# A change to a kernel

A Trainium2 kernel in Tile for eight cores. Each change is traced through the code before it is run; then its result is given, and at the end why.

## The inputs

From the reference program:

~~~python
kernel_name = 'mk_macaron_d1_jaxref_r8_aa2826'
_drawn_inputs = setup_float32
def setup_float32(seed: int=0):
    np.random.seed(seed)
    _w = jnp.asarray
    def _L0_attn_setup():
        import jax, jax.numpy as jnp
        import numpy as np
        from math import sqrt
        ROPE_BASE = 6000.0
        def _rope_tables(seq_len, rope_dim, dtype):
            inv_freq = 1.0 / ROPE_BASE ** (jnp.arange(0, rope_dim, 2, dtype=jnp.float32) / rope_dim)
            t = jnp.arange(seq_len, dtype=jnp.float32)
            freqs = jnp.outer(t, inv_freq)
            emb = jnp.concatenate([freqs, freqs], axis=-1)
            return (jnp.cos(emb).astype(dtype), jnp.sin(emb).astype(dtype))
        def _rotate_half(x):
            x1, x2 = jnp.split(x, 2, axis=-1)
            return jnp.concatenate([-x2, x1], axis=-1)
        key = jax.random.key(0)
        k1, k2, k3 = jax.random.split(key, 3)
        B, S, D = (2, 256, 128)
        H, DK = (16, 64)
        x = jax.random.normal(k1, (B, S, D), dtype=jnp.float32)
        W_qkv = jax.random.normal(k2, (3, H, DK, D), dtype=jnp.float32) * 0.02
        W_o = jax.random.normal(k3, (D, H * DK), dtype=jnp.float32) * 0.02
        return {'x': x, 'W_qkv': W_qkv, 'W_o': W_o}
    _L0_attn_in = _L0_attn_setup()
    def _L0_ffn_setup():
        import jax, jax.numpy as jnp
        import numpy as np
        B, S, D, H, DOUT, E, K = (4, 256, 128, 128, 128, 8, 2)
        key = jax.random.key(0)
        k1, k2, k3, k4 = jax.random.split(key, 4)
        x = jax.random.normal(k1, (B, S, D), dtype=jnp.float32)
        Wr = jax.random.normal(k2, (D, E), dtype=jnp.float32) * 0.02
        Wi = jax.random.normal(k3, (E, D, H), dtype=jnp.float32) * 0.02
        Wo = jax.random.normal(k4, (E, H, DOUT), dtype=jnp.float32) * 0.02
        return {'x': x, 'Wr': Wr, 'Wi': Wi, 'Wo': Wo}
    _L0_ffn_in = _L0_ffn_setup()
    _d = {'L0_attn_x': _L0_attn_in['x'], 'L0_attn_W_qkv': _L0_attn_in['W_qkv'], 'L0_attn_W_o': _L0_attn_in['W_o'], 'L0_ffn_Wr': _L0_ffn_in['Wr'], 'L0_ffn_Wi': _L0_ffn_in['Wi'], 'L0_ffn_Wo': _L0_ffn_in['Wo']}
    _x0 = _d['L0_attn_x']
    _d['L0_attn_x'] = jax.random.normal(jax.random.fold_in(jax.random.key(0), 1), (16, 512, 128), dtype=_x0.dtype)
    del _x0
    return _d
def setup_float32(seed=0):
    import zlib
    import numpy as np
    out = dict(_drawn_inputs(seed))
    spreads = {}
    factors = {'L0_attn_W_qkv': 3.395,
     'L0_attn_W_o': 3.444,
     'L0_ffn_Wr': 5.525,
     'L0_ffn_Wi': 4.832,
     'L0_ffn_Wo': 4.82}
    for name, (base, spread) in spreads.items():
        noise = np.random.default_rng([zlib.crc32(name.encode()), seed]).standard_normal(out[name].shape)
        drawn = base * np.exp(spread * noise) if base else spread * noise
        out[name] = jnp.asarray(drawn.astype(out[name].dtype))
    for name, factor in factors.items():
        out[name] = (out[name] * factor).astype(out[name].dtype)
    return out
def setup_inputs():
    return {k: jnp.asarray(v).astype(jnp.bfloat16) for k, v in setup_float32(0).items()}
~~~

## The kernel

This version passes the check below. Parts that the changes do not touch are left out, as marked.

~~~python
import ml_dtypes
import numpy as np
import concourse.bass as bass
import concourse.tile as tile
from concourse import mybir
BF = mybir.dt.bfloat16
F32 = mybir.dt.float32
ACTF = mybir.ActivationFunctionType
ALU = mybir.AluOpType
AX = mybir.AxisListType
S = 512
D = 128
H = 16
DK = 64
E = 8
B = 2
NU = 4
UT = 256
ROPE_BASE = 6000.0
HP = {'OMq', 'OT', 'LTx', 'OM', 'OTq', 'LTs'}
W = (9,1,1,1,1,8,2,3)
SAFE = 1.0e-25
ENG = mybir.EngineType
KEEP = (1,0,0,0)
KEEPQ = (0, 0)
def input_shard_spec():
    return {"L0_attn_x": (("core_a", "core_b", "hbm"), None, None)}
def _rope_table():
    rope_dim = DK // 2
# ... lines 30 to 32 left out
    emb = np.concatenate([freqs, freqs], axis=-1)
    cos, sin = np.cos(emb).T, np.sin(emb).T.copy()
    sin[: rope_dim // 2] *= -1.0
    cos4, sin4 = np.tile(cos, (4, 1)), np.tile(sin, (4, 1))
    tab = np.zeros((128, 2, 2, UT), ml_dtypes.bfloat16)
    for hf in range(2):
        tab[:, hf, 0] = cos4[:, hf * UT : (hf + 1) * UT]
        tab[:, hf, 1] = sin4[:, hf * UT : (hf + 1) * UT]
    return tab.reshape(128, 4 * UT)
class K:
    def __init__(self, tc, ins, outs):
        self.tc, self.nc, self.ins, self.out = tc, tc.nc, ins, outs[0]
    def run(self):
        tc, nc = self.tc, self.nc
        nc.scalar.preload_act_table_set("natural_log_exp_and_others")
        with (
            tc.sbuf_pool(name="per", bufs=1) as per,
            tc.sbuf_pool(name="wk", bufs=2) as wk,
            tc.tile_pool(name="dr", bufs=1, space=bass.MemoryType.DRAM) as dr,
            tc.psum_pool(name="ps", bufs=2) as ps,
        ):
            self.per, self.wk, self.ps, self.dr = per, wk, ps, dr
            every = per.tile([128, NU, 8, 2 * D], BF, name="every")
            self.every = every
            self.flags = per.tile([128, 8, 1], F32, name="flags")
            with tc.collective(
                replica_groups=[list(range(8))],
                shared_outs=[every[:], self.flags[:]],
                sems=NU + 2,
            ) as cc:
                self.cc = cc
                self.loads()
                self.prologue()
                sched = self.schedule()
                n = 0
                while n < 40:
                    k = 2 if n < 12 else 1
                    if k == 2:
                        self.Aquad(n // 8, n % 8)
                    elif n < 24:
                        self.Apair(n // 8, n % 8)
                    else:
                        self.Aq(n // 8 - 3, n % 8)
                    for i in range(n, n + k):
                        for f, *a in sched.get(i, []):
                            if f.__name__ in HP:
                                with tc.high_priority():
                                    f(*a)
                            else:
                                f(*a)
                    n += k
                self.flushA()
                self.guard()
                with tc.high_priority():
                    self.OTq(1, 1)
                    self.OMq(1)
                    self.F2h(7, 1)
                    c = self.ctx["F2", 7]
                    self.ffn_router(c)
                self.products(self.ctx["F2", 4], 1, big=True, act=8)
                self.ffn_sum(self.ctx["F2", 4], 0, 2, "o")
                self.send(2)
                self.products(self.ctx["F2", 6], 0, big=True, act=8)
                self.ffn_sum(self.ctx["F2", 6], 0, 1, "o")
                self.sendq(0)
                with tc.high_priority():
                    self.products(c, 0, big=False, act=0)
                    self.ffn_sum(c, 0, 1)
                    self.sendq(1)
                for u in range(3):
                    cc.wait_inc(cc.sems[u], 16, acquire=[every[:, u]])
                for t in range(2):
                    cc.wait_inc(cc.sems[3 + t], 16, acquire=[every[:, 3, :, t * D : (t + 1) * D]])
            self.store()
            self.fallback()
    def store(self):
        nc = self.nc
        for u in range(NU):
            b, hf = u // 2, u % 2
            for t in range(2):
                dst = self.out.rearrange("(r b) (h t p) d -> b h t p r d", b=B, h=2, t=2)[b, hf, t]
                nc.sync.dma_start(out=dst, in_=self.every[:, u, :, t * D : (t + 1) * D])
    def guard(self):
        nc, wk = self.nc, self.wk
        rcs = self.rcs[:].rearrange("p u m a b -> p (u m a b)")
        chk = wk.tile([128, 128], F32, name="chk", bufs=1)
        ok = wk.tile([128, 1], F32, name="ok", bufs=1)
        self.okc = wk.tile([128, 1], F32, name="okc", bufs=1)
        ones = self.per.tile([128, 128], F32, name="ones")
        nc.gpsimd.memset(ones[:], 1.0)
        nc.vector.tensor_scalar(chk[:], rcs, SAFE, None, ALU.is_ge)
        nc.vector.scalar_tensor_tensor(chk[:], rcs, 1.0 / SAFE, chk[:], ALU.is_le, ALU.mult)
        nc.vector.tensor_reduce(ok[:], chk[:], axis=AX.X, op=ALU.min)
        p = self.ps.tile([128, 1], F32, name="ok_p", tag="o", bufs=2)
        nc.tensor.matmul(p[:], ones[:], ok[:], start=True, stop=True)
        nc.vector.tensor_copy(self.okc[:], p[:])
        self.cc.remote_dma_broadcast_einops(
            self.flags[:], self.okc[:], remote_sem=self.cc.sems[NU + 1], repeat="R p f -> S p R f"
        )
        self.cc.wait_inc(self.cc.sems[NU + 1], 16, acquire=[self.flags[:]])
        tot = wk.tile([128, 1], F32, name="tot", bufs=1)
        nc.vector.reduce_sum(tot[:], self.flags[:].rearrange("p r o -> p (r o)"), axis=AX.X)
        self.toti = wk.tile([128, 1], mybir.dt.int32, name="toti", bufs=1)
        nc.vector.tensor_copy(self.toti[:], tot[:])
    def fallback(self):
        nc, tc = self.nc, self.tc
        n_ok = nc.values_load(self.toti[0:1, 0:1], min_val=0, max_val=1024)
        with tc.If(n_ok < 1024):
            for u in range(NU):
                self.LTs(u)
                self.LTx(u)
                for g in range(4):
                    self.QKa(u, g)
                    self.QKn(u, g)
                if u % 2 == 1:
                    for v in (u - 1, u):
                        self.ats[v] = self.wk.tile([128, 2, H, DK], BF, name="at", bufs=3)
                        for h in range(H):
                            for qt in range(2):
                                self.attend(v, h, qt)
                        for k in range(4):
                            self.OT(v, k)
                        self.OM(v)
            with tc.collective(
                replica_groups=[list(range(8))], shared_outs=[self.every[:]], sems=NU
            ) as cc:
                self.cc = cc
                for u in range(NU):
                    self.F2h(2 * u, 2)
                    c = self.ctx["F2", 2 * u]
                    self.ffn_router(c)
                    for t in range(2):
                        self.products(c, t, big=False)
                    self.ffn_sum(c, 0, 2)
                    self.send(u)
                for u in range(NU):
                    cc.wait_inc(cc.sems[u], 16, acquire=[self.every[:, u]])
            self.store()
    def attend(self, u, h, qt):
        nc, wk = self.nc, self.wk
        b, nk = u // 2, 2 * (u % 2) + qt + 1
        i, j = h // 4, (h % 4) * 32
        s = self.s_ps([128, 4, 128], name="f_p")
        for kt in range(nk):
            for src in (self.rot, self.nop):
                nc.tensor.matmul(
                    s[:, kt],
                    src[u][j : j + 32, i, 0, qt * 128 : qt * 128 + 128],
# ... lines 181 to 185 left out
        sf = wk.tile([128, 4, 128], F32, name="sf", tag="yprod1", bufs=2)
        nc.scalar.activation(sf[:, 0:nk], s[:, 0:nk], ACTF.Copy, scale=0.125)
        nc.gpsimd.affine_select(
            sf[:, nk - 1], sf[:, nk - 1], [[-1, 128]], ALU.is_ge, -3.0e38, base=0, channel_multiplier=1
        )
        mx = wk.tile([128, 1], F32, name="fmx", bufs=2)
        nc.vector.tensor_reduce(
            mx[:], sf[:, 0:nk].rearrange("p a b -> p (a b)"), axis=AX.X, op=ALU.max
        )
        nc.vector.tensor_scalar(mx[:], mx[:], -1.0, None, ALU.mult)
        pe = wk.tile([128, 4, 128], BF, name="pe", tag="yprod2", bufs=8)
        nc.scalar.activation(pe[:, 0:nk], sf[:, 0:nk], ACTF.Exp, bias=mx[:])
        tp = self.w_ps([128, 4, 128], BF, name="ft_p")
        for kt in range(nk):
            nc.tensor.transpose(tp[:, kt], pe[:, kt], self.ident[:])
        pT = wk.tile([128, 4, 128], BF, name="pT", tag="yprod2", bufs=8)
        nc.vector.tensor_copy(pT[:, 0:nk], tp[:, 0:nk])
        o = self.ps.tile([128, DK + 1], F32, name="fo_p", tag="o", bufs=2)
        for kt in range(nk):
            nc.tensor.matmul(
                o[:], pT[:, kt], self.V[2 * b + kt // 2][:, kt % 2, h], start=kt == 0, stop=kt == nk - 1
            )
        rc = wk.tile([128, 1], F32, name="frc", bufs=2)
        nc.vector.reciprocal(rc[:], o[:, DK : DK + 1])
        nc.vector.tensor_scalar(self.ats[u][:, qt, h], o[:, 0:DK], rc[:], None, ALU.mult)
    def prologue(self):
        self.ctx = {}
        with self.tc.manual_schedule(engines={ENG.PE, ENG.Activation, ENG.DVE}):
            self.head()
    def head(self):
        nc, wk = self.nc, self.wk
        self.warm(W[0])
        xin = self.x[:].rearrange("p b t d -> p (b t) d")
        xTb = self.per.tile([128, 8, D], BF, name="xTb1")
        g = self.per.tile([128, 8, E], F32, name="g8")
        st = wk.tile([128, 8, 6], F32, name="bnst")
        mv = wk.tile([128, 8, 2], F32, name="bnmv")
        rs = self.per.tile([128, 8], F32, name="rs8")
        c = dict(nt=8, xin=xin, xTb=xTb, g=g, prods={}, xo=[x[:] for x in self.x1])
        self.ctx["F1"] = c
        cb = [None, None]
        def xt(b):
            p = self.w_ps([128, 4, D], BF, name="xT_p")
            for t in range(4 * b, 4 * b + 4):
                nc.tensor.transpose(p[:, t - 4 * b], xin[:, t], self.ident[:])
                nc.vector.bn_stats(st[:, t], xin[:, t])
            nc.scalar.copy(xTb[:, 4 * b : 4 * b + 4], p[:])
            for t in range(4 * b, 4 * b + 4):
                nc.vector.bn_aggr(mv[:, t], st[:, t])
        def logits(b):
            lp = self.ps.tile([128, 4, E], F32, name="lg_p", tag="o", bufs=2)
            for t in range(4 * b, 4 * b + 4):
                nc.tensor.matmul(lp[:, t - 4 * b], xTb[:, t], self.wrh[:], start=True, stop=False)
                nc.tensor.matmul(lp[:, t - 4 * b], xTb[:, t], self.wrl[:], start=False, stop=True)
            r = rs[:, 4 * b : 4 * b + 4]
            nc.scalar.activation(r, mv[:, 4 * b : 4 * b + 4, 1], ACTF.Ln, bias=self.eps[:])
            nc.scalar.activation(r, r, ACTF.Exp, scale=-0.5)
            lg = wk.tile([128, 4, E], F32, name="lg4")
            nc.vector.tensor_copy(lg[:], lp[:])
            cb[b] = dict(nt=4, lg=lg, rs=r, gout=g[:, 4 * b : 4 * b + 4])
        xt(0)
        self.weights_router()
        self.warm(W[1])
        logits(0)
        p = self.s_ps([128, E, D], name="wiT_p")
        wiT = self.per.tile([128, E, D], BF, name="wiT")
        for e in range(E):
            nc.tensor.matmul(p[:, e], self.wi[:, e], self.cent[:], start=True, stop=True)
        nc.scalar.copy(wiT[:, 0:4], p[:, 0:4])
        nc.scalar.copy(wiT[:, 4:8], p[:, 4:8])
        self.ffn_router(cb[0])
        xt(1)
        self.warm(W[2])
        self.wall = self.per.tile([128, E, D], BF, name="wall")
        q = self.s_ps([128, E, D], name="wall_p")
        for e in range(E):
            nc.tensor.matmul(q[:, e], wiT[:, e], self.wo[:, e], start=True, stop=True)
        nc.scalar.copy(self.wall[:, 0:4], q[:, 0:4])
        nc.scalar.copy(self.wall[:, 4:8], q[:, 4:8])
        self.warm(W[3])
        wq0 = self.transpose8(self.wq_raw[0], "wq_p")
        self.products(c, 0, big=True)
        self.products(c, 1, big=True, act=4)
        self.weights_qk(0, wq0)
        self.weights_qk(1)
        logits(1)
        self.warm(W[4])
        self.ffn_sum(c, 0, 2)
        self.warm(W[5])
        self.LTs(0)
        self.LTx(0)
        self.warm(W[6])
        self.QKa(0, 0, big=True)
        self.QKn(0, 0)
        self.weights_v()
        self.warm(W[7])
        self.ffn_router(cb[1])
        self.VV(0, 0)
        self.VV(0, 1)
    def schedule(self):
        QKa, QKn, V, relay = self.QKa, self.QKn, self.VV, self.relayout
        OT, OM, LTs, LTx = self.OT, self.OM, self.LTs, self.LTx
        c1 = self.ctx["F1"]
        d = {}
        def at(n, *steps):
            d.setdefault(n, []).extend(steps)
        def qk(u, g):
            QKa(u, g)
            QKn(u, g)
        def f1g(t):
            self.gated(c1, t)
            self.gated(c1, t + 1)
        def f1s1(t):
            self.ffn_sum(c1, t, 2)
        def f1s(t):
            self.ffn_sum2(c1, t, 2)
        def f2r(t0):
            self.ffn_router(self.ctx["F2", t0])
        def f2p(t0, t, act=0):
            self.products(self.ctx["F2", t0], t, big=False, act=act)
        def f2s(t0, t, n=2):
            self.ffn_sum(self.ctx["F2", t0], t, n)
        send, sendq = self.send, self.sendq
        F2h = self.F2h
        def f1p():
            self.products(c1, 2, big=False)
            self.products(c1, 3, big=False, act=4)
        at(0, (f1p,), (qk, 0, 1), (qk, 0, 2), (f1s1, 2), (LTs, 1), (self.bcast_gates, c1, 4))
        at(1, (qk, 0, 3), (LTx, 1))
# ... lines 315 to 325 left out
        at(12, (qk, 3, 0), (OT, 0, 0), (OT, 0, 1))
        at(13, (qk, 3, 1), (relay, 3, 0), (V, 3, 0))
        at(14, (qk, 3, 2), (V, 3, 1), (OT, 0, 2), (OT, 0, 3))
        at(15, (qk, 3, 3), (relay, 3, 1), (OM, 0))
        at(17, (OT, 1, 0), (OT, 1, 1))
        at(18, (OT, 1, 2), (OT, 1, 3), (OM, 1))
        at(19, (F2h, 0, 4))
        at(20, (f2r, 0))
        at(21, (f2p, 0, 0, 4))
        at(22, (f2p, 0, 1, 4))
        at(23, (f2s, 0, 0), (f2p, 0, 2, 4))
        at(24, (send, 0), (OT, 2, 0), (OT, 2, 1))
        at(25, (OT, 2, 2), (OT, 2, 3), (f2p, 0, 3, 4))
        at(26, (OM, 2))
        at(27, (f2s, 0, 2), (send, 1))
        at(32, (self.OTq, 0, 0))
        at(33, (self.OTq, 0, 1), (self.OMq, 0))
        at(34, (F2h, 4, 2))
        at(35, (f2r, 4))
        at(35, (F2h, 6, 1))
        at(36, (f2r, 6))
        at(36, (f2p, 4, 0))
        at(38, (self.OTq, 1, 0))
        return d
    def F2h(self, t0, nt):
        nc, wk = self.nc, self.wk
        xin = self.x2a[:, t0 : t0 + nt]
        p = self.w_ps([128, nt, D], name="xTf_p")
        for t in range(nt):
            nc.tensor.transpose(p[:, t], xin[:, t], self.identf[:])
        xTb = wk.tile([128, 4, D], BF, name="xTb")
        xTf = wk.tile([128, 4, D], F32, name="xTf")
        nc.scalar.copy(xTf[:, 0:nt], p[:])
        if nt == 1:
            nc.vector.tensor_copy(xTb[:, 0:nt], p[:])
        else:
            nc.gpsimd.tensor_copy(xTb[:, 0:nt], xTf[:, 0:nt])
        lp = self.w_ps([128, nt, E], name="lg_p")
        for t in range(nt):
            nc.tensor.matmul(lp[:, t], xTf[:, t], self.wrf[:], start=True, stop=True)
        mv, rs = self.stats([xin[:, t] for t in range(nt)], nt)
        lg = wk.tile([128, nt, E], F32, name=f"lg{nt}")
        nc.vector.tensor_copy(lg[:], lp[:])
        self.ctx["F2", t0] = dict(nt=nt, xin=xin, xTb=xTb, lg=lg, prods={}, rs=rs, t0=t0)
    def w_ps(self, shape, dt=F32, name="w"):
        return self.ps.tile(shape, dt, name=name, tag="w", bufs=2)
    def s_ps(self, shape, dt=F32, name="sb"):
        return self.ps.tile(shape, dt, name=name, tag="s", bufs=2)
    def loads(self):
        nc, per, ins = self.nc, self.per, self.ins
        self.x = per.tile([128, B, 4, D], BF, name="x")
        xin = ins["L0_attn_x"].rearrange("b (t p) d -> p b t d", p=128)
        nc.sync.dma_start(out=self.x[:, 0], in_=xin[:, 0])
        self.wr = per.tile([128, E], BF, name="wr")
        nc.sync.dma_start(out=self.wr[:], in_=ins["L0_ffn_Wr"][:, :])
        nc.sync.dma_start(out=self.x[:, 1], in_=xin[:, 1])
        self.wi = per.tile([128, E, D], BF, name="wi")
        nc.scalar.dma_start(out=self.wi[:], in_=ins["L0_ffn_Wi"].rearrange("e d h -> d e h"))
        self.wo = per.tile([128, E, D], BF, name="wo")
        nc.scalar.dma_start(out=self.wo[:], in_=ins["L0_ffn_Wo"].rearrange("e h d -> h e d"))
        self.wq_raw = [self.wk.tile([128, 8, D], BF, name="wq_raw", tag="xg", bufs=4) for _ in range(3)]
        wq = ins["L0_attn_W_qkv"].rearrange("q h (pl j) d -> (h pl) q j d", j=8)
        for q in range(2):
            nc.sync.dma_start(out=self.wq_raw[q][:], in_=wq[:, q])
        tab = nc.inline_tensor(_rope_table(), "rope_c")
        self.tab = per.tile([128, 2, 2, UT], BF, name="tab")
        nc.sync.dma_start(out=self.tab[:].rearrange("p a b c -> p (a b c)"), in_=tab[:, :])
        nc.sync.dma_start(out=self.wq_raw[2][:], in_=wq[:, 2])
        self.wout_raw = per.tile([128, 8, D], BF, name="wout_raw")
        nc.sync.dma_start(
            out=self.wout_raw[:], in_=ins["L0_attn_W_o"].rearrange("d (c k) -> d c k", c=8)
        )
        self.identf = per.tile([128, 128], F32, name="identf")
        nc.gpsimd.memset(self.identf[:], 1.0)
        nc.gpsimd.affine_select(
            self.identf[:], self.identf[:], [[1, 128]], ALU.is_equal, 0.0, base=0, channel_multiplier=-1
        )
        self.zero = per.tile([128, 512], BF, name="zero")
        nc.vector.memset(self.zero[:], 0.0)
        self.wm = self.ps.tile([128, 512], F32, name="warm_p", tag="o", bufs=2)
        self.ident = per.tile([128, 128], BF, name="ident")
        nc.vector.tensor_copy(self.ident[:], self.identf[:])
        self.cent = per.tile([128, 128], BF, name="cent")
        nc.vector.tensor_scalar(self.cent[:], self.identf[:], 1.0 / 128.0, None, ALU.subtract)
        self.x1 = [per.tile([128, 2, D], F32, name=f"x1_{u}") for u in range(NU)]
        self.x2a = per.tile([128, 2 * NU, D], F32, name="x2a")
        self.x2 = [self.x2a[:, 2 * u : 2 * u + 2] for u in range(NU)]
        self.resa = per.tile([128, 2 * NU, D], BF, name="resa")
        self.rcs = per.tile([128, NU, 8, 2, 2], F32, name="rcs")
        self.eps = per.tile([128, 1], F32, name="eps")
        nc.vector.memset(self.eps[:], 1e-5)
        self.rep = per.tile([128, 8, 8], F32, name="rep")
        nc.gpsimd.memset(self.rep[:], 3.0e38)
        self.rot, self.nop = {}, {}
        self.F = [per.tile([128, 8, 2, UT], BF, name=f"F{u}") for u in range(NU)]
        self.Z = [
            [self.dr.tile([2, 128, 2, 2 * UT], BF, name=f"Z{u}_{k}") for k in range(2)]
            for u in range(NU)
        ]
        self.V = [per.tile([128, 2, H, DK + 1], BF, name=f"V{u}") for u in range(NU)]
        for u in range(NU):
            nc.gpsimd.memset(self.V[u][:, :, :, DK : DK + 1], 1.0)
        self.xT, self.xh, self.ats, self.aT, self.res, self.pend = {}, {}, {}, {}, {}, []
        self.prevA = None
    def warm(self, n):
        for _ in range(n):
            self.nc.tensor.matmul(
                self.wm[:], self.zero[:, 0:128], self.zero[:], start=True, stop=True
            )
    def transpose8(self, src3, name):
        p = self.w_ps([128, 8, 128], BF, name=name)
        for i in range(8):
            self.nc.tensor.transpose(p[:, i], src3[:, i], self.ident[:])
        return p
    def weights_router(self):
        nc, per = self.nc, self.per
        p = self.w_ps([128, E], name="wr_p")
        nc.tensor.matmul(p[:], self.cent[:], self.wr[:], start=True, stop=True)
        self.wrf = per.tile([128, E], F32, name="wrf")
        nc.vector.tensor_copy(self.wrf[:], p[:])
        self.wrh = per.tile([128, E], BF, name="wrh")
        nc.vector.tensor_copy(self.wrh[:], self.wrf[:])
        self.wrl = per.tile([128, E], BF, name="wrl")
        nc.vector.tensor_tensor(self.wrl[:], self.wrf[:], self.wrh[:], ALU.subtract)
    def weights_qk(self, q, p=None):
        nc, per = self.nc, self.per
# ... lines 452 to 455 left out
        w = per.tile([128, 2, H * 32], BF, name=f"wQ{q}")
        pv = p[:].rearrange("d j (h z l) -> d z j h l", z=2, l=4)
        for z in range(2):
            nc.scalar.copy(w[:, z].rearrange("d (h l j) -> d j h l", j=8, l=4), pv[:, z])
        wP = per.tile([128, H, 2, 16], BF, name=f"wP{q}")
        wv = w[:, 0].rearrange("d (h z k) -> d h z k", h=H, z=2)
        for z in range(2):
            nc.gpsimd.tensor_copy(wP[:, :, z], wv[:, :, 1 - z])
        self.wQ.append(w)
        self.wP.append(wP)
    def weights_v(self):
        p = self.transpose8(self.wq_raw[2], "wv_p")
        self.wV = self.per.tile([128, H * DK], BF, name="wV")
        self.nc.scalar.copy(self.wV[:].rearrange("d (p j) -> d j p", j=8), p[:])
    def weights_o(self):
        p = self.transpose8(self.wout_raw, "wout_p")
        self.wOT = self.per.tile([128, 8, D], BF, name="wOT")
        self.nc.scalar.copy(self.wOT[:], p[:])
    def stats(self, xt, nt):
        nc, wk = self.nc, self.wk
        st = wk.tile([128, 8, 6], F32, name="bnst")
        mv = wk.tile([128, 8, 2], F32, name="bnmv")
        rs = wk.tile([128, 8], F32, name="rs", bufs=4)
        for t in range(nt):
            nc.vector.bn_stats(st[:, t], xt[t])
        for t in range(nt):
            nc.vector.bn_aggr(mv[:, t], st[:, t])
        nc.scalar.activation(rs[:, 0:nt], mv[:, 0:nt, 1], ACTF.Ln, bias=self.eps[:])
        nc.scalar.activation(rs[:, 0:nt], rs[:, 0:nt], ACTF.Exp, scale=-0.5)
        return mv, rs
    def ffn_router(self, c):
        nc, wk = self.nc, self.wk
        nt, lg, rs = c["nt"], c["lg"], c["rs"]
        mx = wk.tile([128, nt, 8], F32, name=f"mx{nt}")
        for t in range(nt):
            nc.vector.max(mx[:, t], lg[:, t])
        ex = wk.tile([128, nt, E], F32, name=f"ex{nt}")
        nc.vector.tensor_tensor(
            ex[:], lg[:], mx[:, :, 0:1].to_broadcast([128, nt, E]), ALU.subtract
        )
        nc.vector.tensor_tensor(
            ex[:], ex[:], rs[:, 0:nt].unsqueeze(2).to_broadcast([128, nt, E]), ALU.mult
        )
        nc.scalar.activation(ex[:], ex[:], ACTF.Exp)
        nc.vector.tensor_copy(self.rep[:, 0:nt, 0:2], mx[:, :, 0:2])
        lr = wk.tile([128, nt, E], F32, name=f"lr{nt}")
        for t in range(nt):
            nc.vector.match_replace(lr[:, t], self.rep[:, t], lg[:, t], -3.0e38)
        g = c.get("gout")
        if g is None:
            c["g"] = g = wk.tile([128, nt, E], F32, name=f"g{nt}")[:]
        nc.vector.tensor_tensor(g, lg[:], lr[:], ALU.not_equal)
        nc.vector.tensor_tensor(g, g, ex[:], ALU.mult)
        sm = wk.tile([128, nt], F32, name=f"sm{nt}")
        nc.vector.reduce_sum(sm[:], ex[:], axis=AX.X)
        nc.vector.reciprocal(sm[:], sm[:])
        nc.vector.scalar_tensor_tensor(sm[:], sm[:], 0.5, rs[:, 0:nt], ALU.mult, ALU.mult)
        nc.vector.tensor_tensor(
            g, g, sm[:].unsqueeze(2).to_broadcast([128, nt, E]), ALU.mult
        )
    def products(self, c, t, big, act=0):
        nc, wk = self.nc, self.wk
        g, xTb = c["g"], c["xTb"]
        nq = 1 if big else 2
        ne = E // nq
        outp = []
        for q in range(nq):
            y = self.s_ps([128, E, D], name="yb_p") if big else self.w_ps([128, 4, D], name="y_p")
            for z in range(ne // 4):
                e0 = q * 4 + z * 4
                nc.tensor.matmul(
                    y[:, z * 4 : z * 4 + 4].rearrange("p e d -> p (e d)"),
                    xTb[:, t],
                    self.wall[:, e0 : e0 + 4].rearrange("p e d -> p (e d)"),
                    start=True,
                    stop=True,
                )
            pr = wk.tile([128, ne, D], BF, name="yprod%d" % nq, tag="yprod%d" % nq, bufs=2 if nq == 1 else 8)
            na = act if nq == 1 else min(4, max(0, act - 4 * (1 - q)))
            for e in range(ne - na, ne):
                nc.scalar.activation(
                    pr[:, e], y[:, e], ACTF.Copy, scale=g[:, t, q * ne + e : q * ne + e + 1]
                )
            if na < ne:
                nc.vector.tensor_tensor(
                    pr[:, 0 : ne - na],
                    y[:, 0 : ne - na],
                    g[:, t, q * ne : q * ne + ne - na].unsqueeze(2).to_broadcast([128, ne - na, D]),
                    ALU.mult,
                )
            outp += [pr[:, e] for e in range(ne)]
        c["prods"][t] = outp
    def ffn_out(self, c, t0, n, o):
        if "xo" in c:
            dst = c["xo"][t0 // 2][:, 0:n]
        else:
            dst = self.resa[:, c["t0"] + t0 : c["t0"] + t0 + n]
        self.nc.vector.tensor_tensor(dst, c["xin"][:, t0 : t0 + n], o[:], ALU.add)
    def ffn_sum(self, c, t0, n, tag="w"):
        nc = self.nc
        o = self.ps.tile([128, n, D], F32, name="ffo_p", tag=tag, bufs=2)
        for t in range(n):
            for e in range(E):
                nc.tensor.matmul(
                    o[:, t], self.ident[:], c["prods"][t0 + t][e], start=e == 0, stop=e == E - 1
                )
        self.ffn_out(c, t0, n, o)
    def bcast_gates(self, c, t0=0):
        nc, wk = self.nc, self.wk
        nt = c["nt"]
        p = self.w_ps([nt * E, 128], name="gT_p")
        nc.tensor.transpose(p[:], c["g"][:].rearrange("p t e -> p (t e)"), self.identf[:])
        gT = wk.tile([nt * E, 128], BF, name=f"gT{nt}")
        nc.scalar.copy(gT[:], p[:])
        gd = self.dr.tile([nt * E, 128], BF, name="gd%d" % self.nc.next_id())
        nc.sync.dma_start(out=gd[:], in_=gT[:])
        c["gb"] = {}
        for t in range(t0, nt, 2):
            gb = wk.tile([128, 2 * E, 128], BF, name="gb")
            nc.sync.dma_start(
                out=gb[:].rearrange("p a b -> p (a b)"),
                in_=gd[t * E : (t + 2) * E]
                .rearrange("a b -> (a b)")
                .unsqueeze(0)
                .to_broadcast([128, 2 * E * 128]),
            )
            c["gb"][t] = gb[:, 0:E]
            c["gb"][t + 1] = gb[:, E : 2 * E]
    def gated(self, c, t):
        nc, wk = self.nc, self.wk
        xg = wk.tile([128, E, 128], BF, name="xg", tag="xg", bufs=4)
        nc.vector.tensor_tensor(
            xg[:],
            c["xTb"][:, t].unsqueeze(1).to_broadcast([128, E, 128]),
            c["gb"][t],
            ALU.mult,
        )
        c["prods"][t] = xg
    def ffn_sum2(self, c, t0, n):
        nc = self.nc
        o = self.w_ps([128, n, D], name="ffo_p")
        for t in range(n):
            for e in range(E):
                nc.tensor.matmul(
                    o[:, t], c["prods"][t0 + t][:, e], self.wall[:, e], start=e == 0, stop=e == E - 1
                )
        self.ffn_out(c, t0, n, o)
    def LTs(self, u):
        nc, wk = self.nc, self.wk
        xt = [self.x1[u][:, t] for t in range(2)]
        mv, rs = self.stats(xt, 2)
        xh = wk.tile([128, 2, D], BF, name="xhb")
        for t in range(2):
            eng = nc.vector
            eng.tensor_scalar(
                xh[:, t], xt[t], mv[:, t, 0:1], rs[:, t : t + 1], ALU.subtract, ALU.mult
            )
        self.xh[u] = xh
    def LTx(self, u):
        nc, wk = self.nc, self.wk
        xh = self.xh[u]
        p = self.w_ps([128, UT], BF, name="xbT_p")
        for t in range(2):
            nc.tensor.transpose(p[:, t * 128 : t * 128 + 128], xh[:, t], self.ident[:])
        self.xT[u] = wk.tile([128, UT], BF, name="xbT")
        nc.scalar.copy(self.xT[u][:], p[:])
    def QKa(self, u, i, big=False):
        nc, wk = self.nc, self.wk
        xT = self.xT[u]
        if i == 0:
            self.rot[u] = wk.tile([128, 4, 2, UT], BF, name="rot", bufs=3)
            self.nop[u] = wk.tile([128, 4, 2, UT], BF, name="nop", bufs=3)
        pr = wk.tile([128, 2, 2, UT], BF, name="qkprod", bufs=3)
        if big:
            rb = self.s_ps([128, 2, 2, UT], name="qrb_p")
        for q in range(2):
            r = rb[:, q] if big else self.w_ps([128, 2, UT], name="qr_p")
            nc.tensor.matmul(r[:, 0], self.wQ[q][:, 0, i * 128 : i * 128 + 128], xT[:], start=True, stop=True)
            nc.tensor.matmul(
                r[:, 1],
                self.wP[q][:, i * 4 : i * 4 + 4].rearrange("p a z b -> p (a z b)"),
                xT[:],
                start=True,
                stop=True,
            )
# ... lines 641 to 648 left out
    def QKn(self, u, i):
        n = self.w_ps([128, 2, UT], name="qn_p")
        for q in range(2):
            self.nc.tensor.matmul(
                n[:, q], self.wQ[q][:, 1, i * 128 : i * 128 + 128], self.xT[u][:], start=True, stop=True
            )
        self.nc.scalar.copy(self.nop[u][:, i], n[:])
    def relayout(self, u, k):
        nc = self.nc
        z = self.Z[u][k]
        for rn, src in enumerate((self.rot[u], self.nop[u])):
            nc.sync.dma_start(
                out=z[:, :, rn].rearrange("g w c -> w g c"),
                in_=src[:, 2 * k : 2 * k + 2].rearrange("w g q c -> w g (q c)"),
            )
        nc.sync.dma_start(
            out=self.F[u][:, 4 * k : 4 * k + 4].rearrange("w m q c -> w m (q c)"),
            in_=z[:].rearrange("g (j w) r c -> (w r) (g j) c", j=2),
        )
    def VV(self, u, t):
        nc = self.nc
        for q in range(2):
            v = self.w_ps([128, 8, DK], name="v_p")
            nc.tensor.matmul(
                v[:].rearrange("p a b -> p (a b)"),
                self.xT[u][:, t * 128 : t * 128 + 128],
                self.wV[:, q * 512 : q * 512 + 512],
                start=True,
                stop=True,
            )
            nc.scalar.copy(self.V[u][:, t, q * 8 : q * 8 + 8, 0:DK], v[:])
    def blocks(self, u):
        b, hf = u // 2, u % 2
        if u not in self.ats:
            self.ats[u] = self.wk.tile([128, 2, H, DK], BF, name="at", bufs=3)
        out = []
        if hf == 1:
            out.append([(2 * b, 0, 0, 256, 0), (2 * b, 1, 0, 256, 256)])
        out.append([(u, 0, 0, 256, 0), (u, 1, 128, 128, 256)])
        return out
    def expS(self, s, blk):
        w = blk[-1][3] + blk[-1][4]
        pt = self.wk.tile([128, 2, 512], BF, name="pt", bufs=6)
        self.nc.scalar.activation(pt[:, :, 0:w], s[:, :, 0:w], ACTF.Exp, scale=0.125)
        return pt
    def mask(self, pt):
        dg = pt[:].rearrange("p a (c k) -> p a c k", c=2)[:, :, :, 0:128]
        self.nc.gpsimd.affine_select(
            dg, dg, [[0, 2], [0, 2], [1, 128]], ALU.is_ge, 0.0, base=0, channel_multiplier=-1
        )
# ... lines 699 to 723 left out
    def Aq(self, qt, m):
# ... lines 725 to 740 left out
        pt = self.wk.tile([128, 2, 512], BF, name="pt", bufs=6)
# ... lines 742 to 748 left out
    def flushq(self, m, pt, qt):
        nc, nk = self.nc, 3 + qt
        ob = self.ps.tile([128, 512], F32, name="o_p", tag="o", bufs=2)
        o = ob[:, 0 : 2 * (DK + 1)].rearrange("p (a c) -> p a c", a=2)
        for _ in range(KEEPQ[qt]):
            self.chained(True, ob[:], self.zero[:, 0:128], self.zero[:], start=True, stop=True)
        for a in range(2):
            for kt in range(nk):
                self.chained(True,
                    o[:, a],
                    pt[:, a, kt * 128 : kt * 128 + 128],
                    self.V[2 + kt // 2][:, kt % 2, 2 * m + a],
                    start=kt == 0,
                    stop=kt == nk - 1,
                )
        rc = self.rcs[:, 3, m, qt]
        nc.vector.reciprocal(rc, o[:, :, DK])
        nc.vector.tensor_tensor(
            self.ats[3][:, qt, 2 * m : 2 * m + 2, :],
            o[:, :, 0:DK],
            rc.unsqueeze(2).to_broadcast([128, 2, DK]),
            ALU.mult,
        )
    def Apair(self, u, m):
# ... lines 773 to 789 left out
        self.pend.append((u, m, pts))
    def flushA(self, keep=0):
        while len(self.pend) > keep:
            p = self.pend.pop(0)
            if len(p) == 4:
                self.flushq(*p[1:])
            else:
                self.flush1(*p)
    def chained(self, on, *args, **kw):
        ins = self.nc.tensor.matmul(*args, **kw)
        if on:
            if self.prevA is not None:
                self.tc.add_manual_dep(
                    ins.ins,
                    self.prevA.name,
                    mybir.DependencyInfo(mybir.DependencyClass.NoSync, mybir.DependencyReason.DATA),
                    reason="attention order",
                )
            self.prevA = ins.ins
    def flush1(self, u, m, pts):
        nc, wk, ps = self.nc, self.wk, self.ps
        b, hf = u // 2, u % 2
        ob = ps.tile([128, 512], F32, name="o_p", tag="o", bufs=2)
        o = ob[:, 0 : 4 * (DK + 1)].rearrange("p (a b c) -> p a b c", a=2, b=2)
        for _ in range(KEEP[u]):
# ... lines 815 to 836 left out
    def OT(self, u, g):
        nc = self.nc
        at = self.ats[u]
        if g == 0:
            self.aT[u] = self.wk.tile([128, 8, UT], BF, name="aT")
# ... lines 842 to 854 left out
    def OTq(self, t, g):
        nc = self.nc
        at = self.ats[3]
        if t == 0 and g == 0:
            self.aT[3] = self.wk.tile([128, 8, UT], BF, name="aT")
        p = self.w_ps([128, 4, 128], BF, name="aT_p")
        for c in range(4):
            m = g * 4 + c
            nc.tensor.transpose(
                p[:, c], at[:, t, 2 * m : 2 * m + 2].rearrange("p a k -> p (a k)"), self.ident[:]
            )
        nc.vector.tensor_copy(self.aT[3][:, g * 4 : g * 4 + 4, t * 128 : t * 128 + 128], p[:])
    def OMq(self, t):
        nc, aT = self.nc, self.aT[3]
        o = self.w_ps([128, D], name="wo_p")
        for c in range(8):
            nc.tensor.matmul(
                o[:], aT[:, c, t * 128 : t * 128 + 128], self.wOT[:, c], start=c == 0, stop=c == 7
            )
        nc.vector.tensor_tensor(self.x2[3][:, t], self.x1[3][:, t], o[:], ALU.add)
    def OM(self, u):
        nc, aT = self.nc, self.aT[u]
        o = self.w_ps([128, 2, D], name="wo_p")
        for t in range(2):
            for c in range(8):
                nc.tensor.matmul(
                    o[:, t], aT[:, c, t * 128 : t * 128 + 128], self.wOT[:, c], start=c == 0, stop=c == 7
                )
        nc.vector.tensor_tensor(self.x2[u], self.x1[u][:], o[:], ALU.add)
    def sendq(self, t):
        self.cc.remote_dma_broadcast_einops(
            self.every[:, 3, :, t * D : (t + 1) * D],
            self.resa[:, 6 + t],
            remote_sem=self.cc.sems[3 + t],
            repeat="R p f -> S p R f",
        )
    def send(self, u):
        self.cc.remote_dma_broadcast_einops(
            self.every[:, u],
            self.resa[:, 2 * u : 2 * u + 2].rearrange("p t d -> p (t d)"),
            remote_sem=self.cc.sems[u],
            repeat="R p f -> S p R f",
        )
def kernel(tc: tile.TileContext, ins: dict, outs: list) -> None:
    K(tc, ins, outs).run()
~~~

## The check

Each version is built for the chip and then run in the instruction-level simulator with its race detector on. The run must end, and the outputs must be finite and agree with the reference within bounds. A version can fail by a data race, a semaphore race, a deadlock, NaN or inf, wrong values, a read of memory that it has not written, or a refusal by the build. The simulator fills memory that was never written with NaN and refuses most reads of bytes that still belong to an earlier tile. Tile gives a tile its slot at its first write; tiles of one tag take their slots in the order in which the code first writes them, while other ready work may be reordered; a deadlock over slots is found when the kernel is built.

## Change 1, to the kernel above

~~~diff
--- before.py
+++ after.py
@@ -81,30 +81,13 @@
                             else:
                                 f(*a)
                     n += k
-                self.flushA()
-                self.guard()
-                with tc.high_priority():
-                    self.OTq(1, 1)
-                    self.OMq(1)
-                    self.F2h(7, 1)
-                    c = self.ctx["F2", 7]
-                    self.ffn_router(c)
-                self.products(self.ctx["F2", 4], 1, big=True, act=8)
-                self.ffn_sum(self.ctx["F2", 4], 0, 2, "o")
-                self.send(2)
-                self.products(self.ctx["F2", 6], 0, big=True, act=8)
-                self.ffn_sum(self.ctx["F2", 6], 0, 1, "o")
-                self.sendq(0)
-                with tc.high_priority():
-                    self.products(c, 0, big=False, act=0)
-                    self.ffn_sum(c, 0, 1)
-                    self.sendq(1)
+                with tc.manual_schedule(engines={ENG.PE, ENG.Activation, ENG.DVE}):
+                    self.tail()
                 for u in range(3):
                     cc.wait_inc(cc.sems[u], 16, acquire=[every[:, u]])
                 for t in range(2):
                     cc.wait_inc(cc.sems[3 + t], 16, acquire=[every[:, 3, :, t * D : (t + 1) * D]])
-            self.store()
-            self.fallback()
+            self.fallback(self.store())
     def store(self):
         nc = self.nc
         for u in range(NU):
@@ -118,25 +101,133 @@
         chk = wk.tile([128, 128], F32, name="chk", bufs=1)
         ok = wk.tile([128, 1], F32, name="ok", bufs=1)
         self.okc = wk.tile([128, 1], F32, name="okc", bufs=1)
-        ones = self.per.tile([128, 128], F32, name="ones")
-        nc.gpsimd.memset(ones[:], 1.0)
         nc.vector.tensor_scalar(chk[:], rcs, SAFE, None, ALU.is_ge)
         nc.vector.scalar_tensor_tensor(chk[:], rcs, 1.0 / SAFE, chk[:], ALU.is_le, ALU.mult)
         nc.vector.tensor_reduce(ok[:], chk[:], axis=AX.X, op=ALU.min)
         p = self.ps.tile([128, 1], F32, name="ok_p", tag="o", bufs=2)
-        nc.tensor.matmul(p[:], ones[:], ok[:], start=True, stop=True)
+        nc.tensor.matmul(p[:], self.ones[:], ok[:], start=True, stop=True)
         nc.vector.tensor_copy(self.okc[:], p[:])
         self.cc.remote_dma_broadcast_einops(
             self.flags[:], self.okc[:], remote_sem=self.cc.sems[NU + 1], repeat="R p f -> S p R f"
         )
+    def guard_sum(self):
+        nc, wk = self.nc, self.wk
         self.cc.wait_inc(self.cc.sems[NU + 1], 16, acquire=[self.flags[:]])
         tot = wk.tile([128, 1], F32, name="tot", bufs=1)
         nc.vector.reduce_sum(tot[:], self.flags[:].rearrange("p r o -> p (r o)"), axis=AX.X)
         self.toti = wk.tile([128, 1], mybir.dt.int32, name="toti", bufs=1)
         nc.vector.tensor_copy(self.toti[:], tot[:])
-    def fallback(self):
+    def ymm(self, c, t):
+        nc = self.nc
+        y = self.s_ps([128, E, D], name="yb_p")
+        for z in range(2):
+            nc.tensor.matmul(
+                y[:, z * 4 : z * 4 + 4].rearrange("p e d -> p (e d)"),
+                c["xTb"][:, t],
+                self.wall[:, z * 4 : z * 4 + 4].rearrange("p e d -> p (e d)"),
+                start=True,
+                stop=True,
+            )
+        pr = self.wk.tile([128, E, D], BF, name="yprod", tag="xg", bufs=4)
+        c["prods"][t] = [pr[:, e] for e in range(E)]
+        return c, t, y
+    def gate(self, job, e0, e1):
+        c, t, y = job
+        for e in range(e0, e1):
+            self.nc.scalar.activation(
+                c["prods"][t][e], y[:, e], ACTF.Copy, scale=c["g"][:, t, e : e + 1]
+            )
+    def tail(self):
+        nc, wk = self.nc, self.wk
+        c4, c6 = self.ctx["F2", 4], self.ctx["F2", 6]
+        last = [self.pend.pop(0) for _ in range(2)]
+        self.flushq(*last[0][1:])
+        j4 = self.ymm(c4, 0)
+        self.flushq(*last[1][1:])
+        j5 = self.ymm(c4, 1)
+        self.gate(j4, 0, 8)
+        self.OTq(1, 1)
+        self.OMq(1)
+        xin = self.x2a[:, 7:8]
+        p = self.w_ps([128, 1, D], name="xTf_p")
+        nc.tensor.transpose(p[:, 0], xin[:, 0], self.identf[:])
+        st = wk.tile([128, 6], F32, name="bnst7", bufs=1)
+        mv = wk.tile([128, 2], F32, name="bnmv7", bufs=1)
+        rs = wk.tile([128, 8], F32, name="rs", bufs=4)
+        nc.vector.bn_stats(st[:], xin[:, 0])
+        nc.vector.bn_aggr(mv[:], st[:])
+        self.gate(j5, 0, 4)
+        xTf = wk.tile([128, 4, D], F32, name="xTf")
+        xTb = wk.tile([128, 4, D], BF, name="xTb")
+        nc.scalar.copy(xTf[:, 0:1], p[:])
+        nc.scalar.activation(rs[:, 0:1], mv[:, 1:2], ACTF.Ln, bias=self.eps[:])
+        nc.vector.tensor_copy(xTb[:, 0:1], p[:])
+        lp = self.ps.tile([128, 1, E], F32, name="lg_p", tag="o", bufs=2)
+        nc.tensor.matmul(lp[:, 0], xTf[:, 0], self.wrf[:], start=True, stop=True)
+        self.gate(j5, 4, 5)
+        nc.scalar.activation(rs[:, 0:1], rs[:, 0:1], ACTF.Exp, scale=-0.5)
+        self.gate(j5, 5, 8)
+        c = dict(nt=1, xin=xin, xTb=xTb, prods={}, rs=rs, t0=7)
+        ys = []
+        for q in range(2):
+            y = self.w_ps([128, 4, D], name="y_p")
+            nc.tensor.matmul(
+                y[:].rearrange("p e d -> p (e d)"),
+                xTb[:, 0],
+                self.wall[:, 4 * q : 4 * q + 4].rearrange("p e d -> p (e d)"),
+                start=True,
+                stop=True,
+            )
+            ys.append(y)
+        mx = wk.tile([128, 8], F32, name="mx7", bufs=1)
+        lg = wk.tile([128, E], F32, name="lg7", bufs=1)
+        nc.vector.tensor_copy(lg[:], lp[:, 0])
+        self.guard()
+        nc.vector.max(mx[:], lg[:])
+        ex = wk.tile([128, E], F32, name="ex7", bufs=1)
+        sm = wk.tile([128, 1], F32, name="sm7", bufs=1)
+        nc.vector.tensor_scalar(ex[:], lg[:], mx[:, 0:1], rs[:, 0:1], ALU.subtract, ALU.mult)
+        nc.scalar.activation(ex[:], ex[:], ACTF.Exp, accum_out=sm[:])
+        nc.vector.tensor_copy(self.rep[:, 0, 0:2], mx[:, 0:2])
+        g = wk.tile([128, E], F32, name="g7", bufs=1)
+        nc.vector.match_replace(g[:], self.rep[:, 0], lg[:], -3.0e38)
+        nc.vector.tensor_tensor(g[:], lg[:], g[:], ALU.not_equal)
+        j6 = self.ymm(c6, 0)
+        self.gate(j6, 0, 8)
+        nc.vector.tensor_tensor(g[:], g[:], ex[:], ALU.mult)
+        nc.vector.reciprocal(sm[:], sm[:])
+        nc.vector.scalar_tensor_tensor(sm[:], sm[:], 0.5, rs[:, 0:1], ALU.mult, ALU.mult)
+        nc.vector.tensor_tensor(g[:], g[:], sm[:].to_broadcast([128, E]), ALU.mult)
+        self.ffn_sum(c4, 0, 2, "o")
+        self.send(2)
+        prods = []
+        for q in range(2):
+            pr = wk.tile([128, 4, D], BF, name="yprod2", tag="yprod2", bufs=8)
+            nc.vector.tensor_tensor(
+                pr[:],
+                ys[q][:],
+                g[:, 4 * q : 4 * q + 4].unsqueeze(2).to_broadcast([128, 4, D]),
+                ALU.mult,
+            )
+            prods += [pr[:, e] for e in range(4)]
+        c["prods"][0] = prods
+        self.ffn_sum(c6, 0, 1, "o")
+        self.sendq(0)
+        self.ffn_sum(c, 0, 1)
+        self.sendq(1)
+        self.guard_sum()
+    def store(self):
+        nc = self.nc
+        for u in range(NU):
+            b, hf = u // 2, u % 2
+            for t in range(2):
+                dst = self.out.rearrange("(r b) (h t p) d -> b h t p r d", b=B, h=2, t=2)[b, hf, t]
+                ins = nc.sync.dma_start(out=dst, in_=self.every[:, u, :, t * D : (t + 1) * D])
+        return ins
+    def fallback(self, last):
         nc, tc = self.nc, self.tc
-        n_ok = nc.values_load(self.toti[0:1, 0:1], min_val=0, max_val=1024)
+        with tc.issue_after(last.ins):
+            n_ok = nc.values_load(self.toti[0:1, 0:1], min_val=0, max_val=1024)
         with tc.If(n_ok < 1024):
             for u in range(NU):
                 self.LTs(u)
@@ -344,7 +435,6 @@
         at(35, (f2r, 4))
         at(35, (F2h, 6, 1))
         at(36, (f2r, 6))
-        at(36, (f2p, 4, 0))
         at(38, (self.OTq, 1, 0))
         return d
     def F2h(self, t0, nt):
@@ -397,6 +487,8 @@
         )
         self.identf = per.tile([128, 128], F32, name="identf")
         nc.gpsimd.memset(self.identf[:], 1.0)
+        self.ones = per.tile([128, 128], F32, name="ones")
+        nc.gpsimd.memset(self.ones[:], 1.0)
         nc.gpsimd.affine_select(
             self.identf[:], self.identf[:], [[1, 128]], ALU.is_equal, 0.0, base=0, channel_multiplier=-1
         )
@@ -531,7 +623,7 @@
                     stop=True,
                 )
             pr = wk.tile([128, ne, D], BF, name="yprod%d" % nq, tag="yprod%d" % nq, bufs=2 if nq == 1 else 8)
-            na = act if nq == 1 else min(4, max(0, act - 4 * (1 - q)))
+            na = ne if (nq == 2 and q == 1 and act) else (act if nq == 1 else 0)
             for e in range(ne - na, ne):
                 nc.scalar.activation(
                     pr[:, e], y[:, e], ACTF.Copy, scale=g[:, t, q * ne + e : q * ne + e + 1]
~~~

### Trace

**Step 1. The hunks in order.**
- `run`: the closing sequence becomes `self.tail()` under `manual_schedule` for PE, Activation and DVE. `fallback` now receives the result of `store()`.
- `guard`: split. `ones` moves to `loads` as `self.ones`; the wait on `sems[5]` and `tot`/`toti` move to `guard_sum`.
- New `ymm` (PSUM tag `s`, SBUF tag `xg`), `gate`, and `tail` (tags `o`, `w`, `s`, `xTf`, `xTb`, `rs`, `yprod2`, `xg`, plus seven small one-slot tiles).
- A second `store` that returns its last DMA; `fallback(last)` wraps `values_load` in `issue_after`.
- `schedule`: `f2p` for `(4, 0)` at 36 is removed.
- `loads`: `self.ones` and its memset.
- `products`: a new formula for `na`.

**Step 2. How many entries are in `pend`?** `tail` pops two, and both must be 4-tuples. The bodies that fill it (`Aq`, `Aquad`, part of `Apair`) are left out. The schedule bounds the count: `(self.OTq, 0, 1)` at 33 reads heads m=4..7 of qt 0. m=7 is n=31, so after n=33 only n=32 and n=33 may remain, or the passing code would transpose unwritten `ats`. At most two thus remain if the keep count is constant. `len(p) == 4` leads to `flushq(*p[1:])`, the same unpacking as `last[0][1:]`. A count below two would fail at `pop`; the printed lines do not show the exact number, though a transpose delayed to 33 fits two.

**Step 3. Tag `o` in manual order.** First writes: flush m=6, flush m=7, `lg_p`, `ok_p`, `ffo_p`(c4), `ffo_p`(c6). `lg_p` needs flush 6's slot, whose DVE readers precede it. `ok_p` needs flush 7's, read before `OTq(1,1)`. `ffo`(c4) needs `lg_p`'s, freed by `nc.vector.tensor_copy(lg[:], lp[:, 0])`, which stands before `guard()`. `ffo`(c6) needs `ok_p`'s, freed by the `okc` copy. No slot waits on a later instruction.

**Step 4. Tag `w`.** Order: `aT_p`, `wo_p`, `xTf_p`, `y_p`0, `y_p`1, final `ffo_p`. `xTf_p` needs the DVE copy out of `aT_p`; `y_p`0 needs the `OMq` add. `y_p`1 needs both copies out of `xTf_p`: `nc.scalar.copy(xTf...)` and the DVE copy to `xTb`, written earlier. The two `y_p` tiles stay held until the gated multiplies; between them only `s` and `o` are allocated. The last `ffo_p` comes after those multiplies. That order has no cycle.

**Step 5. Tag `s`, and the order between engines.** j4 and j5 take both slots; j6 needs j4's, freed by `gate(j4, 0, 8)`, far ahead on Activation. Activation runs gate j4, gate j5 0-4, `xTf` copy, Ln, gate j5 4, rs Exp, gate j5 5-8, ex Exp, gate j6. DVE's `tensor_scalar` waits for rs Exp, and ex Exp waits for that; then DVE's `reciprocal(sm)` waits for ex Exp. PE reaches j6 after the guard matmul, which needs only DVE's `ok`. Every cross-engine edge points back in program order, so the fixed order cannot lock.

**Step 6. Do the SBUF slots lose live data?** `xTb` has two slots: F2h(0), F2h(4), F2h(6), then tail reuses F2h(4)'s. Both `ymm(c4, ...)` calls are before that write; c6 keeps its own slot for j6. `xTf` reuses F2h(4)'s, read earlier only. `xg` has four slots of 2048 bytes: j4, j5 and j6 are live together, three of four, and older `gated` tiles end at `ffn_sum2`. `yprod2` takes two of eight. `rs` has four slots and older users have finished their routers.

**Step 7. SBUF total.** Visible `per` tiles come to about 106,464 bytes per partition, with `F` 32,768, `V` 16,640 and `every` 16,384 as the largest. Visible `wk` comes to about 104,700: `rot`, `nop`, `at` and `pt` 12,288 each; `xg`, `yprod2`, `aT` and `gb` 8,192 each; `qkprod` 6,144; the rest smaller. That is roughly 211,200 against about 212,992 (the Trainium skill's SBUF page: 224 KiB less 16 KiB). Growth is seven tiles of 32 bytes or less, 224 in all. `ones` was already in `per`; `yprod` shares `xg`. About 1.5 KB remains, with left-out tiles unknown.

**Step 8. The rewritten router for tile 7.** `tensor_scalar(ex, lg, mx[:, 0:1], rs[:, 0:1], subtract, mult)` equals the two broadcast operations. Both pointer scalars are F32, as the VectorE page requires of two scalars. `accum_out=sm[:]` gives the row sum that `reduce_sum` gave; the activation-tables page describes that accumulator as a sum along the free dimension. `match_replace` writes `g` from `rep[:, 0]`, whose first two columns were just refreshed and whose others hold 3.0e38. `not_equal` then runs in place element by element. The final factor is 0.5·rs/sum as before.

**Step 9. Data written before it is read.** `x2a[:, 7]` is written by `OMq(1)` (x2[3][:, 1]). `lg`, `mx`, `st`, `mv` are written in `tail` before use. `c` lacks `g` and `lg`, but `ffn_sum` uses only `prods` and `ffn_out` uses `xin` and `t0`: destination `resa[:, 7:8]`, sent by `sendq(1)`. c4 fills `resa` 4 and 5 before `send(2)`, c6 fills 6 before `sendq(0)`. c4's t=0 products, dropped at 36, are replaced by j4.

**Step 10. PSUM operands.** Every `gate` reads PSUM and writes bf16 in SBUF. The gated multiplies and output adds take one PSUM input each. Two engines read `xTf_p`, but Tile orders same-bank accesses. Matmul outputs of 512 fp32 fill exactly one bank.

**Step 11. Guard and semaphores.** `guard` still follows all flushes, so `rcs` is complete. Its matmul reads `self.ones`, written by Pool in `loads`. Semaphores 0..5 keep one use each. The removed wait on `sems[5]` reappears in `guard_sum`, before `reduce_sum` reads `flags` and inside the collective. All sends of this collective precede it in code, so no core holds back one of them for a flag; `toti` is written before `values_load`.

**Step 12. `store`, `issue_after`, `products`.** The later `store` overrides the earlier one and returns the last DMA; `.ins` is used the same way in `chained`. The NoSync edge puts the later register load behind an earlier store on the same engine, so it agrees with code order. For `products`, act=4 gives `na` 0 then 4 for the two halves, and act=0 gives 0, both as before; the head's nq=1 calls keep `act`.

**Step 13. Weighing.** No fault was followed to a failure. The riskiest new access is `y_p`1 reusing `xTf_p`'s slot under a fixed order, closed by the two copies placed before it. What remains open is the exact `pend` count and the thin space margin. The forecast is that the version builds and passes.

Verdict before the run: it passes the check (chance of passing: 83 in 100).

### Result

The version passed the check.

## Why change 1 passed

A near version deadlocked:

~~~text
concourse.bass_interp.DeadlockException: Deadlock detected!
Tile y_p_2242 (needed by I-2243, InstMatmult from kernel.py::174) is waiting for a slot of tag 'w' of pool 'ps' (bufs=2); all of that tag's slots are held by lg_p_2233, y_p_2240.
If the tiles on a line above must be live at the same time, raise bufs= for their tag or give some of them another tag.
Core 0, ins I-2252, InstMatmult from kernel.py::108 deadlocked waiting for instruction I-2243, InstMatmult from kernel.py::174 to start in instruction I-2252
Core 0, ins I-2253, InstTensorCopy from kernel.py::109 deadlocked waiting for instruction I-2252, InstMatmult from kernel.py::108 to complete in instruction I-2253
[cut]
~~~

From that version to this one:

~~~diff
--- before.py
+++ after.py
@@ -163,5 +163,5 @@
         nc.scalar.activation(rs[:, 0:1], mv[:, 1:2], ACTF.Ln, bias=self.eps[:])
         nc.vector.tensor_copy(xTb[:, 0:1], p[:])
-        lp = self.w_ps([128, 1, E], name="lg_p")
+        lp = self.ps.tile([128, 1, E], F32, name="lg_p", tag="o", bufs=2)
         nc.tensor.matmul(lp[:, 0], xTf[:, 0], self.wrf[:], start=True, stop=True)
         self.gate(j5, 4, 5)
@@ -181,7 +181,7 @@
             ys.append(y)
         mx = wk.tile([128, 8], F32, name="mx7", bufs=1)
-        self.guard()
         lg = wk.tile([128, E], F32, name="lg7", bufs=1)
         nc.vector.tensor_copy(lg[:], lp[:, 0])
+        self.guard()
         nc.vector.max(mx[:], lg[:])
         ex = wk.tile([128, E], F32, name="ex7", bufs=1)
~~~

The fragile place is the fixed order in `tail()`. Under `manual_schedule`, PE, Activation and DVE keep code order, and tags `w` and `o` have two slots each.

In the near version `lg_p` had tag `w`, and `self.guard()` stood before `nc.vector.tensor_copy(lg[:], lp[:, 0])`. The message says `lg_p_2233` and `y_p_2240` hold both `w` slots while I-2243, the second `y_p` matmul, waits. The guard matmul I-2252 comes later on PE and waits for I-2243 to start. The copy I-2253 (`okc`, on the line after the guard matmul's) waits for I-2252. The `lg` copy that would free `lg_p` stood behind it on DVE, which closes the cycle.

Here `lg_p` has `tag="o"`, so the second `y_p` takes `xTf_p`'s slot, which the ACT and DVE copies free earlier. The `lg` copy also stands before `guard()`. By the code, either edit alone breaks this cycle (not run).

The rule comes from the code and the message: in a fixed order, a slot's last reader must not stand behind an instruction that waits on that slot's next user. The deadlock was found at build, so no program reached a chip.

The trace in hindsight. The forecast was right. Steps 3 and 4 decided it: they freed `lg_p` in `o` before `guard()` and gave the second `y_p` the slot of `xTf_p`.

Step 5's "which needs only DVE's `ok`" is false: the guard matmul also needs `self.ones` from Pool and the `o` slot of flush 7, though both come earlier.

Step 6's "older users have finished their routers" is false for `rs`: four `stats` calls back from the tail the slot was LTs(3)'s, a normalisation, not a router.

Step 8's "as the VectorE page requires of two scalars" should read that the two share one dtype, which two F32 scalars do.

Step 2 rested on left-out lines for `pend`. The result settles that two entries of the right form were there, and that space sufficed.

To carry over. When a sequence is moved under a manual schedule, list each two-slot tag's tiles in write order and check that the last reader of the tile being replaced does not stand, on its engine, behind an instruction waiting for a later instruction of the engine that needs the slot.
